# A change to a kernel

A Trainium2 kernel in raw Bass. Each change is traced through the code before it is run; then its result is given, and at the end why.

## The inputs

The reference program's inputs, by name, type and shape:

~~~text
x: float32 [8, 256, 512]
ctx_2048: float32 [8, 256, 512]
L0_xattn_ssm_kernel: float32 [32, 512]
L0_xattn_D: float32 [32]
L0_ffn_w1: float32 [2048, 512]
L0_ffn_b1: float32 [2048]
L0_ffn_w2: float32 [512, 2048]
L0_ffn_b2: float32 [512]
~~~

## The kernel

This version passes the check below. Parts that the changes do not touch are left out, as marked.

~~~python
from contextlib import ExitStack
import concourse.bass as bass
from concourse import mybir
F32 = mybir.dt.float32
F32R = mybir.dt.float32r
BF16 = mybir.dt.bfloat16
ALU = mybir.AluOpType
ACT = mybir.ActivationFunctionType
AX = mybir.AxisListType
P = 128
MAGIC = 1.5 * 2.0**23
TINY = 1e-20
def view(tensor, offset, dims):
    whole = tensor[:]
    return bass.AP(tensor=whole.tensor, offset=whole.offset + offset,
                   ap=[list(whole.ap[0])] + [list(d) for d in dims])
def build(nc, x, ctx, ssm_kernel, D, w1, b1, w2, b2, out):
    B, CH, L = x.shape
    H = ssm_kernel.shape[0]
    HD = CH // H
    INNER = w1.shape[0]
    LB = L // P
    KB = INNER // P
    NCH = INNER // L
    HALF = HD // 2
    PART = HALF * B * HALF
    NPR = 3 * PART
    ROWS = 2 * HD
    TILES = CH // ROWS
    BAND = L + P
    assert ROWS * B == P and B == HD and L == 512 and TILES % 2 == 0 and NPR <= 512
    def rows_of(ap, t):
        return ap.rearrange("b (t r) d -> t r b d", r=ROWS)[bass.ds(t, 1)]
    kern_dram = nc.dram_tensor("kern_reversed", (2, H, BAND), F32, kind="Internal").ap()
    b1_dram = nc.dram_tensor("b1_parts", (3, INNER), BF16, kind="Internal").ap()
    with ExitStack() as stack:
        def sb(name, shape, dt=F32):
            return stack.enter_context(nc.sbuf_tensor(name, shape, dt))
        def two(name, shape, dt=F32):
            return [sb(f"{name}{i}", shape, dt) for i in range(2)]
        def sem(name):
            return stack.enter_context(nc.semaphore(name))
        def sem2(name):
            return [sem(f"{name}{i}") for i in range(2)]
        ident = sb("ident", [P, P])
# ... lines 46 to 54 left out
        b2_all = sb("b2_all", [P, L])
# ... lines 56 to 61 left out
        band = two("band", [P, 2, 2, L], F32R)
# ... lines 63 to 107 left out
        spare = prod_hi[1][0:H].rearrange("p a b c -> p (a b c)")
        kern_hi = spare[:, 0:BAND]
        kern_lo = spare[:, BAND:2 * BAND]
        w_stage = [y_out_both[:].rearrange("p a b -> p (a b)"),
                   gq_t[:].rearrange("p a b -> p (a b)").bitcast(F32),
                   g[:, 0:2 * L], g[:, 2 * L:4 * L]]
        STAGES = len(w_stage)
        W_PAIRS = INNER // (2 * P)
        w_sign = [gq[:, 0:2 * L], gq[:, 2 * L:4 * L], x1[1][:].bitcast(BF16), x1_b2[1][:].bitcast(BF16)]
        SIGNS = len(w_sign)
# ... lines 118 to 120 left out
        ps_y = [stack.enter_context(nc.psum_tensor(f"ps_y{i}", [P, L], F32)) for i in range(LB)]
        ps_t = stack.enter_context(nc.psum_tensor("ps_t", [P, L], F32))
        ps_b = stack.enter_context(nc.psum_tensor("ps_b", [P, 2 * L], BF16))
        ps_f = [stack.enter_context(nc.psum_tensor(f"ps_f{i}", [P, L], F32)) for i in range(2)]
        w_bank = [ps_f[0][:].bitcast(BF16), ps_f[1][:].bitcast(BF16), ps_b[:]]
        W_BANKS = len(w_bank)
# ... lines 127 to 137 left out
        bias_in = sem("bias_in")
        b2_in = sem("b2_in")
        w_in = [sem(f"w_in{i}") for i in range(STAGES)]
        w_signed = sem("w_signed")
        w_summed = sem2("w_summed")
        w_turned = sem("w_turned")
        w_placed = sem("w_placed")
        table_loaded = sem("table_loaded")
        w_total = sem("w_total")
        w_totalled = sem("w_totalled")
        w_mean_step = sem("w_mean_step")
        w_mean_ready = sem("w_mean_ready")
        x_loaded = sem2("x_loaded")
        c_loaded = sem2("c_loaded")
        res_loaded = sem2("res_loaded")
        band_loaded = sem2("band_loaded")
        stored = sem2("stored")
        stats1_ready = sem("stats1_ready")
        mv1_step = sem("mv1_step")
        mv1_ready = sem("mv1_ready")
        rstd1_ready = sem("rstd1_ready")
        q_ready = sem("q_ready")
        q_turned = sem("q_turned")
        q_t_ready = sem("q_t_ready")
        c_turned = sem("c_turned")
        c_t_ready = sem("c_t_ready")
        prod_ready = sem2("prod_ready")
        hi_ready = sem2("hi_ready")
        lo_ready = sem2("lo_ready")
        conv_ready = sem("conv_ready")
        z_ready = sem("z_ready")
# ... lines 169 to 209 left out
        def pipeline(eng, iteration, drain):
            iteration(0, 0, True, True, False, False)
            iteration(0, 1, True, True, True, False)
            iteration(1, 0, True, True, True, True)
            iteration(1, 1, True, True, True, True)
            with eng.Fori(2, TILES // 2 - 1) as j:
                iteration(j, 0, True, True, True, True)
                iteration(j, 1, True, True, True, True)
            iteration(TILES // 2 - 1, 0, True, True, True, True)
            iteration(TILES // 2 - 1, 1, False, True, True, True)
            drain(TILES // 2 - 1)
        def products_of(half):
            W = HALF * B
            for part, heads, o1, o2 in ((0, 2, 0, 0), (1, 1, 0, W)):
                n = 4 * heads
                base = half * 2 * P
                left = view(c_nat, base + o1, [[2 * W // heads, n], [1, W], [0, HALF]])
                right = view(c_bat, base + o2, [[2 * W // heads, n], [0, HALF], [1, W]])
                if part == 0:
                    dst = view(prod, half * 4 * NPR, [[NPR, 4], [2 * PART, 2], [1, PART]])
                else:
                    dst = view(prod, half * 4 * NPR + PART, [[NPR, 4], [1, PART]])
                yield dst, left, right
        def fold_halves(dst, src, base):
            W = HD * B
            return (view(dst, 0, [[4 * W, LB], [1, 4 * W]]), view(src, base, [[HD * W, LB], [1, 4 * W]]),
                    view(src, base + 4 * W, [[HD * W, LB], [1, 4 * W]]))
        def fold_quarters(z2=z2):
            W = HD * B
            return (view(z2, 0, [[2 * W, LB], [1, 2 * W]]), view(z4, 0, [[4 * W, LB], [1, 2 * W]]),
                    view(z4, 2 * W, [[4 * W, LB], [1, 2 * W]]))
        def fold_last(p, head, z2=z2):
            W = HD * B
            return (view(attn_t[p], head * W, [[P, LB], [1, B], [B, HD]]),
                    view(z2, 0, [[2 * W, LB], [HD, B], [1, HD]]), view(z2, W, [[2 * W, LB], [HD, B], [1, HD]]))
        def before(j, p, n):
            pair, parity = j - (n - p + 1) // 2, (p - n) % 2
            return pair, parity, 2 * pair + parity
        @block.sync
        def _(sp):
            def load_x_and_c(j, p, waits=True):
                t = 2 * j + p
                if waits:
                    sp.wait_ge(q_ready, t - 1)
                sp.dma_start(x_in[p][:], rows_of(x, t)).then_inc(x_loaded[p], 16)
                if waits:
                    sp.wait_ge(c_turned, t - 1)
                sp.dma_start(c_in[p][:], rows_of(ctx, t)).then_inc(c_loaded[p], 16)
            def load_band(j, p, waits=True):
                t = 2 * j + p
                if waits:
                    sp.wait_ge(conv_ready, 2 * LB * (t - 1))
                for part in range(2):
                    whole = kern_dram[part]
                    src = bass.AP(tensor=whole.tensor, offset=whole.offset + 2 * BAND * t,
                                  ap=[[1, P], [BAND, 2], [1, L]])
                    sp.dma_start(band[p][:, part].bitcast(F32), src).then_inc(band_loaded[p], 16)
            def load_residual(j, p, waits=True):
                t = 2 * j + p
                if waits:
                    sp.wait_ge(x1_ready, t - 1)
                sp.dma_start(x_res[p][:], rows_of(x, t)).then_inc(res_loaded[p], 16)
            def store(j, p):
                sp.wait_ge(y_ready, 2 * j + p + 1)
                sp.dma_start(rows_of(out, 2 * j + p), y_out[p]).then_inc(stored[p], 16)
            w1_pairs = w1.rearrange("(k u p) n -> k p u n", u=2, p=P)
            w2_pairs = w2.rearrange("(r p) (k n) -> r k p n", p=P, n=2 * L)
            def load_weights(pairs):
                for k in pairs:
                    if k >= STAGES:
                        sp.wait_ge(w_signed, k + 1 - STAGES)
                        sp.wait_ge(w_summed[k % 2], (k - STAGES) // 2 + 1)
                    if k >= W_PAIRS:
                        src, dst = w2_pairs[(k - W_PAIRS) // 2, k % 2], w_stage[k % STAGES]
                    else:
                        src, dst = w1_pairs[k], w_stage[k % STAGES].rearrange("p (u n) -> p u n", n=L)
                    sp.dma_start(dst, src).then_inc(w_in[k % STAGES], 16)
            load_x_and_c(0, 0, False)
            sp.dma_start(cent[0:H, :], ssm_kernel).then_inc(kern_in, 16)
            sp.dma_start(D_col[:], D.rearrange("(h a) -> h a", a=1)).then_inc(kern_in, 16)
            load_x_and_c(0, 1, False)
            sp.wait_ge(kern_split, 2)
            sp.dma_start(kern_dram[0], kern_hi.bitcast(F32)).then_inc(kern_stored, 16)
            sp.dma_start(kern_dram[1], kern_lo.bitcast(F32)).then_inc(kern_stored, 16)
            sp.wait_ge(kern_stored, 32)
            load_band(0, 0, False)
            load_weights(range(0, STAGES))
            sp.dma_start(b1_cols[:], b1.rearrange("(p n) -> p n", p=P)).then_inc(b1_in, 16)
            sp.dma_start(b2_all[:], b2.rearrange("(a n) -> a n", a=1).to_broadcast([P, L])
                         ).then_inc(b2_in, 16)
            load_band(0, 1, False)
            def iteration(j, p, prepare, convolve, first, second):
                if prepare and not (isinstance(j, int) and 2 * j + p == TILES - 2):
                    load_x_and_c(j + 1, p)
                if first and convolve:
                    pair, parity, _ = before(j, p, -1)
                    if not (isinstance(j, int) and 2 * j + p == TILES - 1):
                        load_band(pair, parity)
                        load_residual(pair, parity)
                if second and not (isinstance(j, int) and 2 * j + p == 2):
                    pair, parity, _ = before(j, p, 3)
                    store(pair, parity)
            load_weights(range(4, 6))
            load_x_and_c(1, 0)
            load_weights(range(6, 8))
            load_residual(0, 0, False)
            sp.wait_ge(b1_step, 5)
            sp.dma_start(b1_dram.rearrange("j (p n) -> p j n", p=P), b1_parts[:]).then_inc(b1_stored, 16)
            load_weights(range(8, 12))
            load_residual(0, 1, False)
            sp.wait_ge(b1_stored, 16)
            sp.wait_ge(pads_set, 5)
            for k in range(3):
                sp.dma_start(bias_rows[3 * k:3 * k + 3, :], b1_dram).then_inc(bias_in, 16)
            load_weights(range(12, 14))
            load_x_and_c(1, 1)
            load_weights(range(14, 16))
            load_band(1, 0)
            load_residual(1, 0)
            iteration(1, 0, True, True, True, True)
            iteration(1, 1, True, True, True, True)
            with sp.Fori(2, TILES // 2 - 1) as j:
                iteration(j, 0, True, True, True, True)
                iteration(j, 1, True, True, True, True)
            iteration(TILES // 2 - 1, 0, True, True, True, True)
            iteration(TILES // 2 - 1, 1, False, True, True, True)
            store(TILES // 2 - 2, 1)
            store(TILES // 2 - 1, 0)
            store(TILES // 2 - 1, 1)
            for p in range(2):
                sp.wait_ge(stored[p], 16 * TILES // 2)
        @block.tensor
        def _(pe):
            def turn_c(j, p):
                t = 2 * j + p
                pe.wait_ge(c_loaded[p], 16 * j + 16)
                pe.wait_ge(q_t_ready, t)
                for lb in range(LB):
                    last = nc.tensor.transpose(ps_t[:, lb * P:(lb + 1) * P],
                                               c_in[p][:, lb * P:(lb + 1) * P], ident[:])
                last.then_inc(c_turned, 1)
            def turn_q(j, p, others):
                t = 2 * j + p
                pe.wait_ge(q_ready, t + 1)
                pe.wait_ge(c_t_ready, 2 * t + 2)
                if others:
                    pe.wait_ge(x1_ready, t - 1)
                for lb in range(LB):
                    last = nc.tensor.transpose(ps_t[:, lb * P:(lb + 1) * P],
                                               q_rev[:, lb * P:(lb + 1) * P], ident[:])
                last.then_inc(q_turned, 1)
            def convolve_head(j, p, head, blocks=range(LB)):
                t = 2 * j + p
                if head == 0 and blocks[0] == 0:
                    pe.wait_ge(band_loaded[p], 32 * j + 32)
                for lb in blocks:
                    if head == 0 and lb % 2 == 0:
                        pe.wait_ge(hi_ready[lb // 2], t + 1)
                        pe.wait_ge(lo_ready[lb // 2], t + 1)
                    if head == 1 or not (isinstance(j, int) and t == 0):
                        pe.wait_ge(z_ready, 2 * LB * t + head * LB + lb - LB + 1)
                    n = 0
                    for mb in range(lb + 1):
                        at = (LB - 1 - (lb - mb)) * P
                        for kpart, ppart in ((0, 0), (0, 1), (1, 0)):
                            src = (prod_hi, prod_lo)[ppart][p]
                            last = nc.tensor.matmul(ps_y[lb][:, 0:NPR],
                                                    band[p][:, kpart, head, at:at + P],
                                                    src[:, mb, head, :],
                                                    start=(n == 0), stop=(n == 3 * lb + 2))
                            n += 1
                    last.then_inc(conv_ready, 1)
            def turn_attention(j, p, others):
                t = 2 * j + p
                pe.wait_ge(attn_ready, 2 * t + 2)
                if others:
                    pe.wait_ge(c_t_ready, 2 * t + 6)
                else:
                    pe.wait_ge(q_t_ready, TILES)
                    pe.wait_ge(x1_ready, t)
                for lb in range(LB):
                    last = nc.tensor.transpose(ps_t[:, lb * P:(lb + 1) * P],
                                               attn_t[p][:, lb, :], ident[:])
                last.then_inc(attn_turned, 1)
            def turn_tokens(j, p, others):
                t = 2 * j + p
                pe.wait_ge(xq_ready, t + 1)
                pe.wait_ge(factors_ready, t + 1)
                if others:
                    pe.wait_ge(gq_t_ready, 2 * t)
                for kb in range(LB + 1):
                    last = nc.tensor.transpose(ps_b[:, kb * P:(kb + 1) * P],
                                               xq[:, kb * P:(kb + 1) * P], ident_bf[:])
                last.then_inc(xq_turned, 1)
            def first_product(j, p, others, chunks=range(NCH)):
                t = 2 * j + p
                pe.wait_ge(xq_t_ready, t + 1)
                for n in chunks:
                    bank = ps_f[(p + n) % 2]
                    if n == 0 and others:
                        pe.wait_ge(g_ready, NCH * t)
                    if n == 1 and others:
                        pe.wait_ge(y_ready, t)
                    if n >= 2:
# ... lines 414 to 417 left out
                    nc.tensor.matmul(bank[:], xq_t[:, LB, :], bias_rows[:, n * L:(n + 1) * L],
                                     start=False, stop=True).then_inc(first_ready, 1)
            def turn_g(j, p, half):
                t = 2 * j + p
                pe.wait_ge(gq_ready, 2 * t + half + 1)
                if half == 0:
                    pe.wait_ge(xq_t_ready, t + 1)
                else:
                    pe.wait_ge(gq_t_ready, 2 * t + 1)
                for k in range(KB // 2):
                    kb = half * KB // 2 + k
                    last = nc.tensor.transpose(ps_b[:, k * P:(k + 1) * P],
                                               gq[:, kb * P:(kb + 1) * P], ident_bf[:])
                last.then_inc(gq_turned, 1)
            def second_product(j, p, blocks):
                t = 2 * j + p
                bank = ps_f[p]
                if blocks[0] == 0:
                    pe.wait_ge(gq_t_ready, 2 * t + 2)
                    pe.wait_ge(g_ready, NCH * t + 3)
                for kb in blocks:
                    last = nc.tensor.matmul(bank[:], gq_t[:, kb, :], w2s[:, kb, :],
                                            start=(kb == 0), stop=(kb == KB - 1))
                if blocks[-1] == KB - 1:
                    last.then_inc(second_ready, 1)
# ... lines 443 to 445 left out
            def turn_weights(pairs):
                for k in pairs:
                    pe.wait_ge(w_signed, k + 1)
                    if k >= W_BANKS:
                        pe.wait_ge(w_placed, k + 1 - W_BANKS)
                    for i in range(8):
                        last = nc.tensor.transpose(w_bank[k % W_BANKS][:, i * P:(i + 1) * P],
                                                   w_sign[k % SIGNS][:, i * P:(i + 1) * P], ident_bf[:])
                    last.then_inc(w_turned, 1)
            def total_weights():
                pe.wait_ge(w_placed, 2 * W_PAIRS)
                pe.wait_ge(w_total, 1)
                nc.tensor.matmul(ps_f[0][:, 0:2], ones[:], abs_sum[:], start=True, stop=True
                                 ).then_inc(w_totalled, 1)
            def iteration(j, p, prepare, convolve, first, second):
                now, one, two_, nxt = (before(j, p, n)[:2] for n in (0, 1, 2, -1))
                start = 2 * j + p if isinstance(j, int) else 99
                if prepare:
                    turn_c(*nxt)
                if start == 1:
                    turn_weights(range(10, 12))
                if convolve:
                    convolve_head(*now, 0, range(0, 2))
                if start < 2:
                    turn_weights(range(0, 1) if start == 0 else range(12, 13))
                if convolve:
                    convolve_head(*now, 0, range(2, 3))
                if start < 2:
                    turn_weights(range(1, 3) if start == 0 else range(13, 14))
                if convolve:
                    convolve_head(*now, 0, range(3, LB))
                if start == 1:
                    turn_weights(range(14, 16))
                if first:
                    turn_attention(*one, prepare)
                if start == 0:
                    turn_weights(range(3, 5))
                if convolve:
                    convolve_head(*now, 1, range(0, 2))
                if start == 0:
                    turn_weights(range(5, 7))
                if start == 1:
                    total_weights()
                if second:
                    turn_g(*two_, 0)
                if convolve:
                    convolve_head(*now, 1, range(2, 3))
                if start == 0:
                    turn_weights(range(7, 8))
                if second:
                    turn_g(*two_, 1)
                if convolve:
                    convolve_head(*now, 1, range(3, LB))
                if start == 0:
                    turn_weights(range(8, 10))
                if second:
                    second_product(*two_, range(0, 3 * KB // 4))
                if first:
                    turn_tokens(*one, second)
                if second:
                    second_product(*two_, range(3 * KB // 4, KB))
                if prepare:
                    turn_q(*nxt, first)
                if start == 1:
                    pe.wait_ge(bias_in, 48)
                    pe.wait_ge(w_mean_ready, 1)
                if first and prepare:
                    first_product(*one, second)
            def first_product_last(j, chunks):
                for n in chunks:
                    for kb in range(LB):
                        nc.tensor.matmul(ps_y[n][:], xq_t[:, kb, :], w1s[:, kb, n * L:(n + 1) * L],
                                         start=(kb == 0), stop=False)
                    nc.tensor.matmul(ps_y[n][:], xq_t[:, LB, :], bias_rows[:, n * L:(n + 1) * L],
                                     start=False, stop=True).then_inc(first_ready, 1)
            def turn_g_last(j, p):
                t = 2 * j + p
# ... lines 523 to 571 left out
        def _(act):
            def place_c(j, p):
                t = 2 * j + p
                act.wait_ge(c_turned, t + 1)
                act.wait_ge(prod_ready[0], 2 * t)
                act.wait_ge(prod_ready[1], 2 * t)
                nc.scalar.activation(c_nat[:], ps_t[:], ACT.Copy).then_inc(c_t_ready, 1)
                G = 4 * LB
                nc.scalar.activation(
                    c_bat[:].rearrange("m (g b i) -> m g b i", g=G, b=B),
                    ps_t[:].rearrange("m (g i b) -> m g b i", g=G, b=B), ACT.Copy).then_inc(c_t_ready, 1)
            def place_q(j, p, reuse):
                t = 2 * j + p
                act.wait_ge(q_turned, t + 1)
                if reuse:
                    act.wait_ge(z_ready, 2 * LB * (t - 1))
                nc.scalar.activation(q_t[p][:].rearrange("p a b -> p (a b)"), ps_t[:], ACT.Copy
                                     ).then_inc(q_t_ready, 1)
            def round_products(j, p, half, reuse):
                t = 2 * j + p
                act.wait_ge(prod_ready[half], 2 * t + 2)
                if half == 0 and reuse:
                    act.wait_ge(conv_ready, 2 * LB * (t - 1))
                nc.scalar.activation(prod_hi[p][:, 2 * half:2 * half + 2], prod[:, 2 * half:2 * half + 2],
                                     ACT.Copy).then_inc(hi_ready[half], 1)
            def bias_factors(j, p, others):
# ... lines 598 to 601 left out
                for part in range(3):
                    left = per_unit1[p][:, part:part + 1]
                    factor = xq[:, L + 3 * part:L + 3 * part + 3]
                    if part < 2:
                        nc.scalar.activation(factor, left.to_broadcast([P, 3]), ACT.Copy).then_inc(factor_step, 1)
                        act.wait_ge(factor_step, 4 * t + 2 * part + 1)
                        nc.scalar.activation(per_unit1[p][:, part + 1:part + 2], factor[:, 0:1], ACT.Identity,
                                             bias=left, scale=-1.0).then_inc(factor_step, 1)
                        act.wait_ge(factor_step, 4 * t + 2 * part + 2)
                    else:
                        nc.scalar.activation(factor, left.to_broadcast([P, 3]), ACT.Copy).then_inc(factors_ready, 1)
            def place_tokens(j, p, others):
                t = 2 * j + p
                act.wait_ge(xq_turned, t + 1)
                if others:
                    act.wait_ge(first_ready, NCH * t)
                nc.scalar.activation(xq_t[:].rearrange("p a b -> p (a b)"), ps_b[:, 0:(LB + 1) * P],
                                     ACT.Copy).then_inc(xq_t_ready, 1)
# ... lines 620 to 634 left out
            def round_g(j, p, half, g=g):
                t = 2 * j + p
                if half == 0:
                    act.wait_ge(to_int2_ready, t + 1)
                part = g[:, half * INNER // 2:(half + 1) * INNER // 2]
                nc.scalar.activation(part, part, ACT.Identity, bias=magic[:], scale=to_int2[p][:]
                                     ).then_inc(g_rounded, 1)
            def place_g(j, p, half, others):
                t = 2 * j + p
                act.wait_ge(gq_turned, 2 * t + half + 1)
                if half == 0 and others:
                    act.wait_ge(second_ready, t)
                nc.scalar.activation(gq_t[:, half * KB // 2:(half + 1) * KB // 2, :].rearrange("p a b -> p (a b)"),
                                     ps_b[:], ACT.Copy).then_inc(gq_t_ready, 1)
# ... lines 649 to 653 left out
            def sign_weights(pairs):
                for k in pairs:
                    act.wait_ge(w_in[k % STAGES], 16 * (k // STAGES + 1))
                    if k >= SIGNS:
                        act.wait_ge(w_turned, k + 1 - SIGNS)
                    nc.scalar.activation(w_sign[k % SIGNS], w_stage[k % STAGES], ACT.Sign).then_inc(w_signed, 1)
                    if k % 2 == 0:
                        if k:
                            act.wait_ge(w_summed[0], k // 2)
                        m, n = k // W_PAIRS, k % W_PAIRS
                        nc.scalar.activation(w_dump[:], w_stage[k % STAGES], ACT.Abs,
                                             accum_out=abs_sums[:, m, n:n + 1]).then_inc(w_summed[0], 1)
            def iteration(j, p, prepare, convolve, first, second):
                now, one, two_, nxt = (before(j, p, n)[:2] for n in (0, 1, 2, -1))
                start = 2 * j + p if isinstance(j, int) else 99
                if start == 0:
                    sign_weights(range(0, 1))
                if prepare:
                    place_c(*nxt)
                if start < 2:
                    sign_weights(range(1, 5) if start == 0 else range(12, 16))
                if start == 1:
                    nc.scalar.activation(gelu_first[:], magic[:], ACT.Gelu).then_inc(table_loaded, 1)
                if second:
                    round_g(*two_, 0)
                    round_g(*two_, 1)
                if second:
                    place_g(*two_, 0, start != 2)
                if prepare:
                    round_products(*nxt, 0, first)
                if start == 0:
                    sign_weights(range(5, 7))
                if second:
                    place_g(*two_, 1, True)
                if prepare:
                    round_products(*nxt, 1, first)
                if start == 0:
                    sign_weights(range(7, 12))
                if first:
                    bias_factors(*one, second)
                    place_tokens(*one, second)
                if prepare:
                    place_q(*nxt, first)
                if first and prepare:
                    gelu(*one, second)
            def place_half(j, p):
                t = 2 * j + p
                act.wait_ge(gq_turned, 2 * t + 1)
                act.wait_ge(second_ready, t)
                nc.scalar.activation(gq_t[:, KB // 2:, :].rearrange("p a b -> p (a b)"),
                                     ps_b[:], ACT.Copy).then_inc(gq_t_ready, 1)
            def drain(j):
                gelu(j, 0, True)
                bias_factors(j, 1, True)
                place_tokens(j, 1, True)
                act.wait_ge(z4_ready, 2 * TILES)
                round_g(j, 0, 0)
                gelu(j, 1, False, range(0, 2), g_last)
                place_half(j, 0)
                gelu(j, 1, False, range(2, NCH), g_last)
                round_g(j, 1, 0, g_last)
                place_half(j, 1)
            pipeline(act, iteration, drain)
        @block.gpsimd
        def _(pool):
            pe_ = nc.gpsimd
            def make_rstd1(j, p):
                t = 2 * j + p
                pool.wait_ge(mv1_ready, t + 1)
                pe_.tensor_tensor(rstd1[p][:], var1[p][:], minus_half[:], ALU.pow).then_inc(rstd1_ready, 1)
            def multiply_c(j, p, half):
                t = 2 * j + p
                pool.wait_ge(c_t_ready, 2 * t + 2)
                if half == 0:
                    pool.wait_ge(hi_ready[0], t)
                    pool.wait_ge(hi_ready[1], t)
                    pool.wait_ge(lo_ready[0], t)
                    pool.wait_ge(lo_ready[1], t)
                for dst, left, right in products_of(half):
                    pe_.tensor_tensor(dst, left, right, ALU.mult).then_inc(prod_ready[half], 1)
            def remainders(j, p, half):
                t = 2 * j + p
                pool.wait_ge(hi_ready[half], t + 1)
                at = slice(2 * half, 2 * half + 2)
                pe_.tensor_tensor(prod_lo[p][:, at], prod[:, at], prod_hi[p][:, at].bitcast(F32),
                                  ALU.subtract).then_inc(lo_ready[half], 1)
            def sum_head1(j, p):
                t = 2 * j + p
                pool.wait_ge(z4_ready, 2 * t + 2)
                pool.wait_ge(attn_ready, 2 * t + 1)
                pe_.tensor_tensor(*fold_quarters(), ALU.add).then_inc(sum_step, 1)
                pool.wait_ge(sum_step, 2 * t + 2)
                pe_.tensor_tensor(*fold_last(p, 1), ALU.add).then_inc(attn_ready, 1)
            def make_norm1(j, p):
                t = 2 * j + p
                pool.wait_ge(var2_ready, t + 1)
                pe_.tensor_tensor(norm1[p][:], var2[p][:], minus_half[:], ALU.pow).then_inc(norm1_ready, 1)
            def add_b2(j, p, reuse):
                t = 2 * j + p
                pool.wait_ge(x1_ready, t + 1)
                if reuse:
                    pool.wait_ge(y_ready, t - 1)
                pe_.tensor_tensor(x1_b2[p][:], x1[p][:], b2_all[:], ALU.add).then_inc(x1_b2_ready, 1)
            def make_norm2(j, p):
                t = 2 * j + p
                pool.wait_ge(gsum_ready, t + 1)
                pe_.tensor_tensor(gsum[p][:], gsum[p][:], inner_eps[:], ALU.add).then_inc(gsum_step, 1)
                pool.wait_ge(gsum_step, t + 1)
                pe_.tensor_tensor(norm2[p][:], gsum[p][:], minus_half[:], ALU.pow).then_inc(norm2_ready, 1)
            for m, value in ((ident, 0.0), (ones, 1.0), (magic, MAGIC), (minus_half, -0.5),
                             (inner_eps, INNER * 1e-6)):
                pe_.memset(m[:], value).then_inc(consts_set, 1)
            pool.wait_ge(consts_set, 5)
            pe_.affine_select(out=ident[:], in_=ident[:], compare_op=ALU.not_equal, fill=1.0, base=0,
                              pattern=[[-1, P]], channel_multiplier=1).then_inc(pads_set, 1)
            pool.wait_ge(pads_set, 1)
            pe_.tensor_copy(ident_bf[:], ident[:]).then_inc(pads_set, 1)
            pe_.memset(kern_rev[:, L:BAND], 0.0).then_inc(pads_set, 1)
            pe_.memset(bias_rows[:], 0.0).then_inc(pads_set, 1)
            pe_.memset(xq[:], 0.0).then_inc(pads_set, 1)
            make_rstd1(0, 0)
            multiply_c(0, 0, 1)
            remainders(0, 0, 1)
            pool.wait_ge(b2_in, 16)
            def iteration(j, p, prepare, convolve, first, second):
                now, one, two_, nxt = (before(j, p, n)[:2] for n in (0, 1, 2, -1))
                if second:
                    make_norm2(*two_)
                if prepare:
                    make_rstd1(*nxt)
                    multiply_c(*nxt, 0)
                    multiply_c(*nxt, 1)
                if first:
                    make_norm1(*one)
                if prepare:
                    remainders(*nxt, 0)
                if first:
                    add_b2(*one, not (isinstance(j, int) and 2 * j + p <= 2))
                if prepare:
                    remainders(*nxt, 1)
                if convolve and prepare:
                    sum_head1(*now)
                if convolve and not prepare:
                    pool.wait_ge(z4_ready, 2 * TILES - 1)
                    pool.wait_ge(q_turned, TILES)
                    pe_.tensor_tensor(*fold_quarters(q_rev), ALU.add).then_inc(sum_step, 1)
                    pool.wait_ge(sum_step, 2 * TILES - 1)
                    pe_.tensor_tensor(*fold_last(now[1], 0, q_rev), ALU.add).then_inc(attn_ready, 1)
            def drain(j):
                make_norm1(j, 1)
                add_b2(j, 1, True)
                make_norm2(j, 0)
                make_norm2(j, 1)
            pipeline(pool, iteration, drain)
        @block.vector
        def _(dve):
            v = nc.vector
            def stats1(j, p):
                dve.wait_ge(x_loaded[p], 16 * j + 16)
                v.bn_stats(stats1_buf[:], x_in[p][:]).then_inc(stats1_ready, 1)
            def variance1(j, p):
                t = 2 * j + p
                v.bn_aggr(mv1[p][:], stats1_buf[:]).then_inc(mv1_step, 1)
                dve.wait_ge(mv1_step, t + 1)
                v.tensor_scalar(var1[p][:], mv1[p][:, 1:2], 1e-5, None, ALU.add).then_inc(mv1_ready, 1)
            def make_q(j, p):
                t = 2 * j + p
                dve.wait_ge(rstd1_ready, t + 1)
                dve.wait_ge(q_turned, t)
                v.tensor_scalar(view(q_rev, 0, [[P, LB], [1, P]]), view(x_in[p], P - 1, [[P, LB], [-1, P]]),
                                mv1[p][:, 0:1], rstd1[p][:], ALU.subtract, ALU.mult).then_inc(q_ready, 1)
            def multiply_q(j, p, head, blocks, prepare=False, first=False):
                t = 2 * j + p
                if prepare:
                    dve.wait_ge(stats1_ready, t + 2)
                if first:
                    dve.wait_ge(stats2_ready, t)
                W = HALF * B
                if head == 0:
                    dve.wait_ge(q_t_ready, t + 1)
                for lb in blocks:
                    at = (head * LB + lb) * HD * HD * B
                    dve.wait_ge(conv_ready, 2 * LB * t + head * LB + lb + 1)
                    v.tensor_tensor(view(z, at, [[HALF, 2], [HD, W], [1, HALF]]),
                                    view(ps_y[lb], 0, [[PART, 2], [HALF, W], [1, HALF]]),
                                    view(q_t[p], lb * P + head * 2 * W, [[0, 2], [1, W], [0, HALF]]), ALU.mult)
                    v.tensor_tensor(view(z, at + HALF * HD * B, [[1, HD], [HD, B], [HD * B, HALF]]),
                                    view(ps_y[lb], PART, [[W, HD], [HALF, B], [1, HALF]]),
                                    view(q_t[p], lb * P + (head * 2 + 1) * W, [[0, HD], [1, B], [B, HALF]]),
                                    ALU.mult).then_inc(z_ready, 1)
            def sum_first_step(j, p, head, reuse):
                t = 2 * j + p
                dve.wait_ge(z_ready, 2 * LB * t + (head + 1) * LB)
                if head == 0 and reuse:
                    dve.wait_ge(attn_ready, 2 * t)
                if head == 1:
                    dve.wait_ge(sum_step, 2 * t + 1)
                v.tensor_tensor(*fold_halves(z4, z, head * LB * HD * HD * B), ALU.add).then_inc(z4_ready, 1)
            def sum_second_step(j, p, head):
                t = 2 * j + p
                dve.wait_ge(z4_ready, 2 * t + head + 1)
                v.tensor_tensor(*fold_quarters(), ALU.add).then_inc(sum_step, 1)
            def sum_last_step(j, p, head, reuse):
                t = 2 * j + p
                dve.wait_ge(sum_step, 2 * t + head + 1)
                if reuse:
                    dve.wait_ge(attn_turned, t - 1)
                v.tensor_tensor(*fold_last(p, head), ALU.add).then_inc(attn_ready, 1)
            def residual_and_stats2(j, p, reuse):
                t = 2 * j + p
                dve.wait_ge(attn_turned, t + 1)
                dve.wait_ge(res_loaded[p], 16 * j + 16)
                if reuse:
                    dve.wait_ge(x1_b2_ready, t - 1)
                v.tensor_tensor(view(x1[p], 0, [[P, LB], [1, P]]), view(ps_t, P - 1, [[P, LB], [-1, P]]),
                                view(x_res[p], 0, [[P, LB], [1, P]]), ALU.add).then_inc(x1_ready, 1)
                dve.wait_ge(x1_ready, t + 1)
                v.bn_stats(stats2_buf[:], x1[p][:]).then_inc(stats2_ready, 1)
            def variance2(j, p):
                t = 2 * j + p
                if isinstance(j, int):
                    dve.wait_ge(stats2_ready, t + 1)
                v.bn_aggr(mv2[p][:], stats2_buf[:]).then_inc(mv2_step, 1)
                dve.wait_ge(mv2_step, 2 * t + 1)
                v.tensor_scalar(var2[p][:], mv2[p][:, 1:2], L * (1 + 1e-6), L * 1e-5 * 1e-6, ALU.mult, ALU.add
                                ).then_inc(var2_ready, 1)
                v.tensor_scalar(cent[:], x1[p][:], mv2[p][:, 0:1], None, ALU.subtract).then_inc(mv2_step, 1)
                dve.wait_ge(mv2_step, 2 * t + 2)
                v.tensor_reduce(cmax[p][:], cent[:], AX.X, ALU.max, apply_absolute_value=True
                                ).then_inc(cmax_ready, 1)
            def largest_normalised(t, largest, norm, step):
                v.tensor_scalar(biggest[:, 0:1], largest[:], norm[:], 1e-5, ALU.mult, ALU.max).then_inc(step, 1)
            def invert_largest(t, step):
                dve.wait_ge(step, 2 * t + 1)
                v.reciprocal(biggest[:, 1:2], biggest[:, 0:1]).then_inc(step, 1)
            def scales(t, norm, mean_of, step, to_int, to_int_done, unit, unit_done):
                dve.wait_ge(step, 2 * t + 2)
                v.tensor_scalar(to_int[:], biggest[:, 1:2], norm[:], 127.0, ALU.mult, ALU.mult
                                ).then_inc(to_int_done, 1)
                v.tensor_scalar(unit[:], biggest[:, 0:1], 1.0 / 127.0, mean_of, ALU.mult, ALU.mult
                                ).then_inc(unit_done, 1)
            def scale_tokens(j, p):
                t = 2 * j + p
                dve.wait_ge(cmax_ready, t + 1)
                dve.wait_ge(norm1_ready, t + 1)
                largest_normalised(t, cmax[p], norm1[p], scale1_step)
                invert_largest(t, scale1_step)
                dve.wait_ge(scale1_step, 2 * t + 2)
                v.tensor_scalar(per_unit1[p][:, 0:1], biggest[:, 1:2], 127.0, w_mean_inv[:, 0:1],
                                ALU.mult, ALU.mult).then_inc(per_unit1_ready, 1)
                scales(t, norm1[p], w_mean[:, 0:1], scale1_step, to_int1[p], to_int1_ready,
                       unit1[p], unit1_ready)
            def quantise_tokens(j, p, others):
                t = 2 * j + p
                dve.wait_ge(to_int1_ready, t + 1)
                v.tensor_scalar(cent[:], cent[:], to_int1[p][:], MAGIC, ALU.mult, ALU.add).then_inc(xq_step, 1)
                dve.wait_ge(xq_step, t + 1)
                if others:
                    dve.wait_ge(xq_turned, t)
                v.tensor_scalar(xq[:, 0:L], cent[:], MAGIC, 127.0, ALU.subtract, ALU.min).then_inc(xq_ready, 1)
            def largest_g(j, p, chunks, g=g):
                t = 2 * j + p
                for n in chunks:
                    dve.wait_ge(g_ready, NCH * t + n + 1)
                    v.tensor_reduce(gmaxs[p][:, n:n + 1], g[:, n * L:(n + 1) * L], AX.X, ALU.max,
                                    apply_absolute_value=True).then_inc(gmaxs_ready, 1)
            def combine_g(j, p):
                t = 2 * j + p
                dve.wait_ge(gmaxs_ready, NCH * t + NCH)
                v.tensor_reduce(gmax[p][:], gmaxs[p][:], AX.X, ALU.max).then_inc(gmax_ready, 1)
                dve.wait_ge(squares_ready, NCH * t + NCH)
                v.tensor_reduce(gsum[p][:], gsums[p][:], AX.X, ALU.add).then_inc(gsum_ready, 1)
            def scale_g(j, p):
                t = 2 * j + p
                dve.wait_ge(gmax_ready, t + 1)
                dve.wait_ge(norm2_ready, t + 1)
                largest_normalised(t, gmax[p], norm2[p], scale2_step)
                invert_largest(t, scale2_step)
                scales(t, norm2[p], w_mean[:, 1:2], scale2_step, to_int2[p], to_int2_ready,
                       unit2[p], unit2_ready)
            def quantise_g(j, p, half, others):
                t = 2 * j + p
                dve.wait_ge(g_rounded, 2 * t + half + 1)
                if others and half == 0:
                    dve.wait_ge(gq_turned, 2 * t)
                at = slice(half * INNER // 2, (half + 1) * INNER // 2)
                v.tensor_scalar(gq[:, at], g[:, at], MAGIC, 127.0, ALU.subtract, ALU.min).then_inc(gq_ready, 1)
            def output(j, p, reuse):
                t = 2 * j + p
                dve.wait_ge(second_ready, t + 1)
                dve.wait_ge(x1_b2_ready, t + 1)
                dve.wait_ge(unit2_ready, t + 1)
                if reuse:
                    dve.wait_ge(stored[p], 16 * j)
                v.scalar_tensor_tensor(y_out[p], ps_f[p][:], unit2[p][:], x1_b2[p][:],
                                       ALU.mult, ALU.add).then_inc(y_ready, 1)
# ... lines 950 to 966 left out
            v.tensor_tensor(prod_lo[0][:, 0:2], prod[:, 0:2], prod_hi[0][:, 0:2].bitcast(F32),
                            ALU.subtract).then_inc(lo_ready[0], 1)
            def split_b1():
                dve.wait_ge(b1_in, 16)
                v.tensor_copy(b1_parts[:, 0], b1_cols[:]).then_inc(b1_step, 1)
                dve.wait_ge(b1_step, 1)
                v.tensor_tensor(b1_cols[:], b1_cols[:], b1_parts[:, 0], ALU.subtract).then_inc(b1_step, 1)
                dve.wait_ge(b1_step, 2)
                v.tensor_copy(b1_parts[:, 1], b1_cols[:]).then_inc(b1_step, 1)
                dve.wait_ge(b1_step, 3)
                v.tensor_tensor(b1_cols[:], b1_cols[:], b1_parts[:, 1], ALU.subtract).then_inc(b1_step, 1)
                dve.wait_ge(b1_step, 4)
                v.tensor_copy(b1_parts[:, 2], b1_cols[:]).then_inc(b1_step, 1)
            def place_weights(pairs):
                for k in pairs:
                    dve.wait_ge(w_turned, k + 1)
                    src = w_bank[k % W_BANKS]
                    if k >= W_PAIRS:
                        at = k % 2 * 8
                        block = (k - W_PAIRS) // 2
                        dst = w2s[:, at:at + 8, block * P:(block + 1) * P]
                        v.tensor_copy(dst, src.rearrange("p (c n) -> p c n", n=P)).then_inc(w_placed, 1)
                    else:
                        v.tensor_copy(view(w1s, 2 * k * P, [[P, 2], [INNER, LB], [1, P]]),
                                      src.rearrange("p (u c n) -> p u c n", u=2, n=P)).then_inc(w_placed, 1)
            def sum_weights(k):
                dve.wait_ge(w_in[k % STAGES], 16 * (k // STAGES + 1))
                m, n = k // W_PAIRS, k % W_PAIRS
                v.tensor_reduce(abs_sums[:, m, n:n + 1], w_stage[k % STAGES], AX.X, ALU.add,
                                apply_absolute_value=True).then_inc(w_summed[1], 1)
            def total_of_weights():
                for i in range(2):
                    dve.wait_ge(w_summed[i], W_PAIRS)
                v.tensor_reduce(abs_sum[:], abs_sums[:], AX.X, ALU.add).then_inc(w_total, 1)
            def mean_of_weights():
                dve.wait_ge(w_totalled, 1)
                v.tensor_scalar(w_mean[:], ps_f[0][:, 0:2], 1.0 / (INNER * L), TINY,
                                ALU.mult, ALU.max).then_inc(w_mean_step, 1)
                dve.wait_ge(w_mean_step, 1)
                v.reciprocal(w_mean_inv[:], w_mean[:]).then_inc(w_mean_ready, 1)
            def iteration(j, p, prepare, convolve, first, second):
                now, one, two_, nxt = (before(j, p, n)[:2] for n in (0, 1, 2, -1))
                start = 2 * j + p if isinstance(j, int) else 99
                if second:
                    largest_g(*two_, range(3, NCH))
# ... lines 1012 to 1020 left out
                if convolve:
                    multiply_q(*now, 0, range(0, 1), prepare)
                if prepare and start > 0:
                    variance1(*nxt)
                if start < 2:
                    sum_weights(1 if start == 0 else 13)
                if second:
                    scale_g(*two_)
                if convolve:
                    multiply_q(*now, 0, range(1, 2))
                if start < 2:
                    place_weights(range(0, 1) if start == 0 else range(12, 13))
                if convolve:
                    multiply_q(*now, 0, range(2, 3))
                if start < 2:
                    place_weights(range(1, 3) if start == 0 else range(13, 14))
                    sum_weights(3 if start == 0 else 15)
                if second:
                    quantise_g(*two_, 0, start != 2)
                if prepare:
                    make_q(*nxt)
                if convolve:
                    multiply_q(*now, 0, range(3, LB))
                if second:
                    quantise_g(*two_, 1, True)
# ... lines 1046 to 1050 left out
                if start == 0:
                    place_weights(range(3, 5))
                    sum_weights(5)
                if convolve:
                    multiply_q(*now, 1, range(0, 1), first=first)
                if first:
                    variance2(*one)
                if convolve and not first:
                    multiply_q(*now, 1, range(1, 2))
                if start == 0:
                    place_weights(range(5, 7))
                    sum_weights(7)
                    split_b1()
                if start == 1:
                    mean_of_weights()
                if first:
                    scale_tokens(*one)
                if first:
                    quantise_tokens(*one, second)
                if convolve and first:
                    multiply_q(*now, 1, range(1, 2))
                if convolve:
                    multiply_q(*now, 1, range(2, 3))
                if start == 0:
                    place_weights(range(7, 8))
# ... lines 1076 to 1078 left out
                if second:
                    output(*two_, start > 3)
                if convolve and prepare:
                    sum_second_step(*now, 0)
                if convolve:
                    multiply_q(*now, 1, range(3, LB))
                if convolve and prepare:
                    sum_last_step(*now, 0, start > 1)
                if start == 0:
                    place_weights(range(8, 10))
                    sum_weights(11)
                if convolve:
                    sum_first_step(*now, 1, False)
                if first and prepare:
                    largest_g(*one, range(0, 3))
            def quantise_last(j, p, g):
# ... lines 1095 to 1106 left out
            def place_half(j, p):
                t = 2 * j + p
                dve.wait_ge(gq_turned, 2 * t + 2)
                dve.wait_ge(second_ready, t)
                v.tensor_copy(gq_t[:, 0:KB // 2, :].rearrange("p a b -> p (a b)"), ps_b2).then_inc(half_gq_t_ready, 1)
# ... lines 1112 to 1134 left out
_INS = ["x", "ctx_2048", "L0_xattn_ssm_kernel", "L0_xattn_D", "L0_ffn_w1", "L0_ffn_b1", "L0_ffn_w2", "L0_ffn_b2"]
def kernel(**inputs):
# ... lines 1137 to 1141 left out
    for name in _INS:
        a = _np.ascontiguousarray(inputs[name])
        arrays[f"in_{name}"] = a
        args.append(nc.dram_tensor(f"in_{name}", a.shape, mybir.dt.from_np(a.dtype), kind="ExternalInput").ap())
    out = nc.dram_tensor("out", inputs["x"].shape, F32, kind="ExternalOutput").ap()
# ... lines 1147 to 1149 left out
~~~

## The check

Each version is built for the chip and then run in the instruction-level simulator with its race detector on. The run must end, and the outputs must be finite and agree with the reference within bounds. A version can fail by a data race, a semaphore race, a deadlock, NaN or inf, wrong values, a read of memory that it has not written, or a refusal by the build. The simulator fills memory that was never written with NaN and refuses most reads of bytes that still belong to an earlier tile.

## Change 1, to the kernel above

~~~diff
--- before.py
+++ after.py
@@ -259,11 +259,11 @@
                 t = 2 * j + p
                 if waits:
                     sp.wait_ge(conv_ready, 2 * LB * (t - 1))
-                for part in range(2):
-                    whole = kern_dram[part]
-                    src = bass.AP(tensor=whole.tensor, offset=whole.offset + 2 * BAND * t,
-                                  ap=[[1, P], [BAND, 2], [1, L]])
-                    sp.dma_start(band[p][:, part].bitcast(F32), src).then_inc(band_loaded[p], 16)
+                for head in range(2):
+                    whole = kern_dram[0]
+                    src = bass.AP(tensor=whole.tensor, offset=whole.offset + BAND * (2 * t + head),
+                                  ap=[[1, P], [H * BAND, 2], [1, L]])
+                    sp.dma_start(band[p][:, :, head].bitcast(F32), src).then_inc(band_loaded[p], 16)
             def load_residual(j, p, waits=True):
                 t = 2 * j + p
                 if waits:
@@ -291,12 +291,12 @@
             sp.wait_ge(kern_split, 2)
             sp.dma_start(kern_dram[0], kern_hi.bitcast(F32)).then_inc(kern_stored, 16)
             sp.dma_start(kern_dram[1], kern_lo.bitcast(F32)).then_inc(kern_stored, 16)
+            load_weights(range(0, 1))
             sp.wait_ge(kern_stored, 32)
             load_band(0, 0, False)
-            load_weights(range(0, STAGES))
+            load_weights(range(1, STAGES))
             sp.dma_start(b1_cols[:], b1.rearrange("(p n) -> p n", p=P)).then_inc(b1_in, 16)
-            sp.dma_start(b2_all[:], b2.rearrange("(a n) -> a n", a=1).to_broadcast([P, L])
-                         ).then_inc(b2_in, 16)
+            load_weights(range(4, 6))
             load_band(0, 1, False)
             def iteration(j, p, prepare, convolve, first, second):
                 if prepare and not (isinstance(j, int) and 2 * j + p == TILES - 2):
@@ -309,18 +309,20 @@
                 if second and not (isinstance(j, int) and 2 * j + p == 2):
                     pair, parity, _ = before(j, p, 3)
                     store(pair, parity)
-            load_weights(range(4, 6))
             load_x_and_c(1, 0)
             load_weights(range(6, 8))
-            load_residual(0, 0, False)
             sp.wait_ge(b1_step, 5)
             sp.dma_start(b1_dram.rearrange("j (p n) -> p j n", p=P), b1_parts[:]).then_inc(b1_stored, 16)
-            load_weights(range(8, 12))
-            load_residual(0, 1, False)
+            load_weights(range(8, 10))
+            load_residual(0, 0, False)
+            sp.dma_start(b2_all[:], b2.rearrange("(a n) -> a n", a=1).to_broadcast([P, L])
+                         ).then_inc(b2_in, 16)
             sp.wait_ge(b1_stored, 16)
             sp.wait_ge(pads_set, 5)
             for k in range(3):
                 sp.dma_start(bias_rows[3 * k:3 * k + 3, :], b1_dram).then_inc(bias_in, 16)
+            load_weights(range(10, 12))
+            load_residual(0, 1, False)
             load_weights(range(12, 14))
             load_x_and_c(1, 1)
             load_weights(range(14, 16))
@@ -360,8 +362,8 @@
                 last.then_inc(q_turned, 1)
             def convolve_head(j, p, head, blocks=range(LB)):
                 t = 2 * j + p
-                if head == 0 and blocks[0] == 0:
-                    pe.wait_ge(band_loaded[p], 32 * j + 32)
+                if blocks[0] == 0:
+                    pe.wait_ge(band_loaded[p], 32 * j + 16 * head + 16)
                 for lb in blocks:
                     if head == 0 and lb % 2 == 0:
                         pe.wait_ge(hi_ready[lb // 2], t + 1)
@@ -750,6 +752,8 @@
                 pe_.tensor_tensor(norm1[p][:], var2[p][:], minus_half[:], ALU.pow).then_inc(norm1_ready, 1)
             def add_b2(j, p, reuse):
                 t = 2 * j + p
+                if isinstance(j, int) and t == 0:
+                    pool.wait_ge(b2_in, 16)
                 pool.wait_ge(x1_ready, t + 1)
                 if reuse:
                     pool.wait_ge(y_ready, t - 1)
@@ -774,7 +778,6 @@
             make_rstd1(0, 0)
             multiply_c(0, 0, 1)
             remainders(0, 0, 1)
-            pool.wait_ge(b2_in, 16)
             def iteration(j, p, prepare, convolve, first, second):
                 now, one, two_, nxt = (before(j, p, n)[:2] for n in (0, 1, 2, -1))
                 if second:
@@ -1030,6 +1033,8 @@
                     multiply_q(*now, 0, range(1, 2))
                 if start < 2:
                     place_weights(range(0, 1) if start == 0 else range(12, 13))
+                if start == 0:
+                    split_b1()
                 if convolve:
                     multiply_q(*now, 0, range(2, 3))
                 if start < 2:
@@ -1060,7 +1065,6 @@
                 if start == 0:
                     place_weights(range(5, 7))
                     sum_weights(7)
-                    split_b1()
                 if start == 1:
                     mean_of_weights()
                 if first:
~~~

### Trace

1. The hunks, in order.
 - `load_band`: one DMA per `head` instead of one per `part`. Touches `kern_dram`, `band[p]` and `band_loaded[p]`.
 - SP start: weight pair 0 goes ahead of the `kern_stored` wait. Pairs 4 and 5 go ahead of `load_band(0, 1, False)`. The `b2_all` load leaves this place.
 - SP second phase: `load_residual(0, 0)`, the `b2_all` load, the bias rows, pairs 10 and 11 and `load_residual(0, 1)` change order.
 - `convolve_head`: the wait becomes `32 * j + 16 * head + 16`, for both heads.
 - `add_b2`: a wait on `b2_in` for t = 0. The Pool start loses the same wait.
 - Vector: `split_b1()` moves from after `sum_weights(7)` to after `place_weights(range(0, 1))`.

2. Addresses of the new band load. `kern_dram` is (2, H, BAND), so part 1 lies H*BAND elements after part 0. The source is `offset + BAND * (2 * t + head)` with dims [1,128], [H*BAND,2], [1,512], so partition m, part k, column c reads `kern_dram[k, 2t+head, m+c]`. The largest m+c is 127+511 = 638, and BAND is 640. The last head, 2(TILES-1)+1 = CH/HD - 1, is H-1 and inside. The destination `band[p][:, :, head]` is [128, 2, 512] with partitions in dim 0 and a contiguous last dim. The old load put the same value at `band[p][m, k, head, c]`, so the contents are unchanged. Both sides have 128 in their slowest dim, and the F32 bitcast is kept, so no cast enters the DMA.

3. Does pair 0 land on live bytes? `w_stage[0]` is `y_out_both`, while the kernel halves are in `prod_hi[1]` and `ssm_kernel` went to `cent`. No printed line puts these in one buffer. Part of the allocation and of the Vector start is left out, and nothing is assumed about it. The first sign, `act.wait_ge(w_in[0], 16)`, still gates the reader.

4. Can SP stall for ever at pairs 4 and 5?
 - Pair 4 needs `w_signed` 1 and `w_summed[0]` 1, both from `sign_weights(range(0, 1))` on pair 0.
 - Pair 5 needs `w_signed` 2 and `w_summed[1]` 1. The second comes from `sum_weights(1)`, which follows `multiply_q(0,0)` block 0, hence `conv_ready` 1, hence band 0.
 - Band 0 and pairs 1 to 3 are issued before these waits. `place_c` of tile 1 needs `c_loaded[1]`, also issued earlier. SP gets through.
 - Band 1 is issued afterwards, and its first reader is PE iteration t = 1. No wait leading to pair 5 needs it.

5. Does the moved `split_b1` close a cycle? It waits for `b1_in` 16, whose DMA follows pairs 1 to 3 with no wait between. The five steps keep their own waits 1 to 4. SP then meets `b1_step` 5 after pairs 6 and 7. Pair 7 needs `w_summed[1]` 2 from `sum_weights(3)`, which comes after `split_b1` on Vector and after `place_weights(range(1, 3))`. Those need `w_turned` 3 and so signs of pairs 0 to 2, already in. No cycle.

6. The later SP order.
 - Pairs 8 and 9 need `w_signed` 5 and 6, `w_summed[0]` 3 and `w_summed[1]` 3. The last is `sum_weights(5)`, whose input pair 5 is issued.
 - The bias rows need `b1_stored` 16 and `pads_set` 5. The five pad increments precede Pool's loop and no longer sit behind anything on `b2_in`.
 - Pairs 10 and 11 need `w_signed` 7 and 8, `w_summed[0]` 4 and `w_summed[1]` 4, that is pairs 6 and 7.
 - `sum_weights(11)` at the end of Vector's iteration 0 needs pair 11, which depends on `sum_weights(7)`, earlier on the same queue.
 - PE waits for `bias_in` 48 late in iteration 1. `res_loaded[0]` is used for t = 0 in iteration 1 too. Both producers are reachable.
 Part of `iteration` is left out; the printed waits show no deadlock.

7. Is `b2_all` read before it is loaded? Iteration (0, 1) has `first`, and `before(0, 1, 1)` gives pair 0, parity 0, so `add_b2(0, 0, ...)` takes the new branch: `isinstance(j, int) and t == 0`. It waits for `b2_in` 16 just ahead of the only kind of instruction that reads `b2_all`. Later adds follow that wait in Pool's program order. The wait lost at the start is covered.

8. The band wait, j = 0, p = 0. SP issues two DMAs back to back:
 - head 0: `band[0][:, :, 0]`, `.then_inc(band_loaded[0], 16)`
 - head 1: `band[0][:, :, 1]`, `.then_inc(band_loaded[0], 16)`
 No SP wait stands between them. PE for head 0 waits for 32*0 + 0 + 16 = 16, and for head 1 waits for 32. Which DMA does the value 16 stand for? The increments available are 16 from head 0 and 16 from head 1 on one semaphore. The Trainium skill's DMA page says each engine posts +1 separately, that completion is not FIFO per issuing engine, and that with two DMAs in flight on one semaphore the early completions of the second can fill the count of the first. So 9 increments of head 0 and 7 of head 1 meet the wait while some of head 0's columns are not written.

9. Does another wait order head 0's load before its matmuls? `hi_ready` and `lo_ready` concern the products. `z_ready` concerns the PSUM banks and is skipped at t = 0 for head 0. None follows from a band DMA, so `matmul(..., band[p][:, kpart, 0, ...])` rests on the value 16 alone.

10. The other trips. At j = 1, p = 0 (t = 2) the load follows `conv_ready` 8, all of tile 0, and head 1 of tile 0 waited for 32. Old increments are therefore spent, but head 0 now waits for 48 with two DMAs supplying 33 to 64: the same ambiguity. The last tile has it as well. Head 1's wait, 32j + 32, needs both full counts and is sound. So was the old wait, which only asked for the pair's total.

11. Compare the other shared counts. `kern_stored` is waited at 32 for two DMAs and `bias_in` at 48 for three, both full totals. `x_loaded[p]` gets a new DMA only after `q_ready`, which follows the consumption of the previous one. Only `band_loaded` now has a partial target with two DMAs outstanding.

12. Weighing. The relayout, the SP reorder, the `b2_in` move and `split_b1` all close on printed waits. What remains is the wait of 16 (32j + 16 in general), which increments of either head's DMA can meet. It is present at the first convolution, before any later effect. The unordered read of `band` is its consequence, so the ambiguous wait should be what is reported first. The forecast is a semaphore race, with some doubt over whether the detector treats two DMAs of one queue as ordered.

Verdict before the run: it fails with a semaphore race (chance of passing: 17 in 100).

### Result

The version failed with a semaphore race.

~~~text
SemaphoreRace: PE (I-293) waits for semaphore $131 band_loaded0 >= 16, which can be met by SP (I-63) (incremented it to 16) and also by SP (I-64) (incremented it to 32): on hardware the wait may pass after either.
~~~

## Trying a fix

Step 8 found it: `band_loaded0 >= 16` is PE's head 0 wait, and I-63 and I-64 are SP's loads of head 0 and head 1, raising one semaphore to 16 and 32. Each head needs its own semaphore; waiting for 32 would undo the early start.

~~~diff
--- before.py
+++ after.py
@@ -151,5 +151,5 @@
         c_loaded = sem2("c_loaded")
         res_loaded = sem2("res_loaded")
-        band_loaded = sem2("band_loaded")
+        band_loaded = [sem2(f"band{i}_loaded") for i in range(2)]
         stored = sem2("stored")
         stats1_ready = sem("stats1_ready")
@@ -264,5 +264,5 @@
                     src = bass.AP(tensor=whole.tensor, offset=whole.offset + BAND * (2 * t + head),
                                   ap=[[1, P], [H * BAND, 2], [1, L]])
-                    sp.dma_start(band[p][:, :, head].bitcast(F32), src).then_inc(band_loaded[p], 16)
+                    sp.dma_start(band[p][:, :, head].bitcast(F32), src).then_inc(band_loaded[p][head], 16)
             def load_residual(j, p, waits=True):
                 t = 2 * j + p
@@ -364,5 +364,5 @@
                 t = 2 * j + p
                 if blocks[0] == 0:
-                    pe.wait_ge(band_loaded[p], 32 * j + 16 * head + 16)
+                    pe.wait_ge(band_loaded[p][head], 16 * j + 16)
                 for lb in blocks:
                     if head == 0 and lb % 2 == 0:
~~~

Each wait of 16 * j + 16 now names one head's DMA. The next DMA on that semaphore follows `conv_ready` 2 * LB * (t - 1), after PE passed the wait, so counts cannot mix. Two more semaphores are needed, and their total is not printed. A left-out use of `band_loaded`, or an order lost with the earlier `b2_in` wait or the moved loads, could still fail; the printed waits show neither. Chance of passing: 83 in 100.

The patched version passed the check.

The run confirms that a semaphore for each buffer and head, the matching increment and the wait `16 * j + 16` together remove the race and bring no other failure in this check; the patched version was not run on a chip. The patch cures the fault and keeps head 0's early start and the rest of the change, at the price of two semaphores. "Each head needs its own semaphore" is too strong: an SP wait between the two DMAs would also do.

## Why change 1 failed

The rule is in the message and in the Trainium skill's DMA page: a wait for part of the sum of two DMAs in flight on one semaphore identifies neither, since engines post their +1 independently. The passing kernel had the same two unordered increments but waited for `32 * j + 32`, which only both full counts can meet. A chip could start head 0's matmuls while some of head 0's bytes of `band` have not landed, so harm is possible there; this version was not run on a chip.

The trace in hindsight. The forecast was right, and by the right cause. Step 8 decided it, with 9 + 7 = 16 as a mixture that meets the wait. Step 9 rightly found no other printed wait that orders head 0's load. Recounted, step 10 holds: the wait is 48, the load follows `conv_ready` 8, and the increments run from 33 to 64.

One remark in step 6 is false, though harmless: the pad increments "no longer" sit behind `b2_in`. Before the change, too, all five `pads_set` increments stood ahead of `pool.wait_ge(b2_in, 16)` in Pool's order, so that wait did not hold them back. Step 11's "Only `band_loaded`" rests partly on left-out lines, since two DMAs also raise `kern_in` and its waits are not printed. Steps 3 and 6 say that they lean on unseen lines; the pass of the patched version shows no fault there in this check. The result settles step 12's doubt: the checker does not take these two DMAs from one issuing queue as completing in order.

To carry over. When a wait for the full total of several DMAs on one semaphore is split into earlier partial waits, check each increment that a partial wait does not count. It is safe if it is ordered after that wait, or after the increments that the wait counts; if it is ordered after neither, the partial value does not show which transfer is complete.
